# A change to a kernel

A Trainium2 kernel in raw Bass. Each change is traced through the code before it is run; then its result is given, and at the end why.

## The inputs

From the reference program:

~~~python
kernel_name = 'mk_seq_postln_d2_jaxref_r8_107ed4'
~~~

The reference program's inputs, by name, type and shape:

~~~text
L0_attn_x: float32 [16, 256, 128]
L0_attn_W_qkv: float32 [128, 384]
L0_attn_b_qkv: float32 [384]
L0_attn_W_proj: float32 [128, 128]
L0_attn_b_proj: float32 [128]
L0_ffn_q_nw: float32 [255, 128]
L0_ffn_q_nb: float32 [255]
L0_ffn_q_w1: float32 [256, 128, 16]
L0_ffn_q_b1: float32 [256, 16]
L0_ffn_q_w2: float32 [256, 16, 128]
L0_ffn_q_b2: float32 [256, 128]
L0_ffn_k_nw: float32 [255, 128]
L0_ffn_k_nb: float32 [255]
L0_ffn_k_w1: float32 [256, 128, 16]
L0_ffn_k_b1: float32 [256, 16]
L0_ffn_k_w2: float32 [256, 16, 128]
L0_ffn_k_b2: float32 [256, 128]
L0_ffn_v_nw: float32 [255, 128]
L0_ffn_v_nb: float32 [255]
L0_ffn_v_w1: float32 [256, 128, 16]
L0_ffn_v_b1: float32 [256, 16]
L0_ffn_v_w2: float32 [256, 16, 128]
L0_ffn_v_b2: float32 [256, 128]
L0_ffn_f_nw: float32 [255, 128]
L0_ffn_f_nb: float32 [255]
L0_ffn_f_w1: float32 [256, 128, 16]
L0_ffn_f_b1: float32 [256, 16]
L0_ffn_f_w2: float32 [256, 16, 128]
L0_ffn_f_b2: float32 [256, 128]
L1_attn_Wg: float32 [128, 128]
L1_attn_bg: float32 [128]
L1_attn_Wv: float32 [128, 128]
L1_attn_bv: float32 [128]
L1_attn_Wd: float32 [128, 128]
L1_attn_bd: float32 [128]
L1_ffn_Wqkv: float32 [6, 128, 3072]
L1_ffn_q_scale: float32 [6, 64]
L1_ffn_k_scale: float32 [6, 64]
L1_ffn_Wo: float32 [6, 1024, 128]
L1_ffn_ln_g: float32 [6, 128]
L1_ffn_ln_b: float32 [6, 128]
L1_ffn_W1: float32 [6, 128, 682]
L1_ffn_b1: float32 [6, 682]
L1_ffn_W2: float32 [6, 341, 128]
L1_ffn_b2: float32 [6, 128]
~~~

## The kernel

This version passes the check below. Parts that the changes do not touch are left out, as marked.

~~~python
from contextlib import ExitStack
import numpy as np
import concourse.bass as bass
from concourse import mybir
F32 = mybir.dt.float32
BF16 = mybir.dt.bfloat16
F32R = mybir.dt.float32r
U32 = mybir.dt.uint32
I32 = mybir.dt.int32
ALU = mybir.AluOpType
ACT = mybir.ActivationFunctionType
AX_X = mybir.AxisListType.X
SEQS = 16
T = 256
D = 128
# ... lines 16 to 23 left out
A_HEADS = 16
# ... lines 25 to 33 left out
def causal_attention(nc, dram, X, rows_dram, ident):
    with ExitStack() as ctx:
        def sb(name, shape, dt=F32):
            return ctx.enter_context(nc.sbuf_tensor("a_" + name, shape, dt))
# ... lines 38 to 57 left out
        V = sb("V", [128, 2, 2, A_HEADS, 32])
# ... lines 59 to 73 left out
        banks = [ctx.enter_context(nc.psum_tensor(f"a_bank{i}", [128, 512], F32)) for i in range(8)]
# ... lines 75 to 79 left out
        def wait(eng, name, seq, per=1, part=None):
# ... lines 81 to 101 left out
        def _(sp):
# ... lines 103 to 109 left out
            for rows in rows_dram:
                for part in range(4):
                    sp.dma_start(rows.rearrange("(q p n) c -> q p (n c)", q=4, p=128)[part], zeros[:]).then_inc(s["rows_cleared"], 16)
            sp.wait_ge(s["rows_cleared"], 16 * 4 * len(rows_dram))
        @block.tensor
        def _(pe):
# ... lines 116 to 139 left out
            def score_banks(pair, mask, left, right, rows, j, left_late, right_late, par, done):
                gs = range(4) if j == 0 else range(2 * j - 2, 2 * j)
                width = 512 // len(gs)
                masked = slice(0, 128) if j == 0 or mask is mask_k else slice(128, 256)
# ... lines 144 to 148 left out
                for n, g in enumerate(gs):
                    for job, i in pair:
                        at = slice(64 * (i % 2), 64 * (i % 2) + rows)
                        mm = nc.tensor.matmul(banks[job % 4][:, width * n:width * n + width], left[at, par, 2 * g + i // 2, left_late],
                                              right[at, par, 2 * g + i // 2, right_late], start=False, stop=n == len(gs) - 1,
                                              skip_group_check=True)
                        if n == len(gs) - 1:
                            mm.then_inc(s[done], 1)
            def scores(k, par, job):
# ... lines 158 to 169 left out
                if j == 0:
                    score_banks(pair, mask_q, qs, ks, A_ROWS, j, slice(0, 128), slice(0, 128), par, "s_done")
                else:
                    score_banks(pair, mask_q, qs, ks, A_ROWS, j, slice(128, 256), slice(0, 256), par, "s_done")
            def scores_turned(p, was, job):
# ... lines 175 to 184 left out
                if j == 0:
                    score_banks(pair, mask_k, ks, qs, A_AUG, j, slice(128, 256), slice(128, 256), was, "st_done")
                else:
                    score_banks(pair, mask_k, ks, qs, A_AUG, j, slice(0, 128), slice(0, 256), was, "st_done")
            def attend(t, par, G):
# ... lines 190 to 197 left out
                bank, at = banks[6 + G // 2], 256 * (G % 2)
                for tile in range(2):
                    for i in range(4):
                        rhs = PTa[:, par, i, G, :] if tile == 0 else PTb[:, par, i, G, :]
                        mm = nc.tensor.matmul(bank[32 * i:32 * i + 32, at + 128 * tile:at + 256], V[:, par, tile, 4 * G + i, :], rhs,
                                              start=tile == 0, stop=tile == 1, skip_group_check=True)
                mm.then_inc(s["pv_done"], 1)
            def values_turned(t, gp):
# ... lines 206 to 208 left out
                for tile in range(2):
                    for g in range(2):
                        at = 256 * tile + 128 * g
                        mm = nc.tensor.transpose(banks[6 + gp][:, at:at + 128], raw[:, gp, 256 * g + 128 * tile:256 * g + 128 * tile + 128],
# ... lines 213 to 289 left out
        def _(act):
            act.wait_ge(s["bias_done"], 1)
            act.wait_ge(s["memset_done"], 5)
            def first_piece(k, job):
# ... lines 294 to 297 left out
                for g in range(2):
                    G = 2 * (job % 4) + g
# ... lines 300 to 302 left out
            def second_piece(k, job):
# ... lines 304 to 310 left out
                nc.scalar.activation(second[:, job % 2, :], rest[:, job % 2, :], ACT.Copy, scale=later[:, job // 4, 1:2])\
# ... lines 312 to 322 left out
            def take_values(t, gp):
# ... lines 324 to 327 left out
                nc.scalar.activation(raw[:, gp, :], banks[6 + gp][:], ACT.Copy).then_inc(s["raw_ready"], 1)
            def take_turned_back(t):
# ... lines 330 to 333 left out
                nc.scalar.activation(yT[:], banks[6][:, 0:T], ACT.Copy).then_inc(s["yt_ready"], 1)
# ... lines 335 to 361 left out
        def _(pool):
            nc.gpsimd.memset(eps[:], 1e-5).then_inc(s["memset_done"], 1)
            nc.gpsimd.memset(mean_w[:], 1.0 / 128).then_inc(s["memset_done"], 1)
            nc.gpsimd.memset(V[:], 0.0).then_inc(s["memset_done"], 1)
            pool.wait_ge(s["memset_done"], 3)
            nc.gpsimd.memset(V[:, :, :, :, A_DH:A_DH + 1], 1.0).then_inc(s["memset_done"], 1)
# ... lines 368 to 395 left out
        def _(dve):
# ... lines 397 to 400 left out
            def rest_of(k, job):
# ... lines 402 to 408 left out
                for g in range(2):
                    G = 2 * (job % 4) + g
                    cols = slice(256 * g, 256 * g + 256)
# ... lines 412 to 414 left out
            def values(k, par):
# ... lines 416 to 419 left out
                nc.vector.tensor_tensor(V[:, par, :, :, 0:A_DH], banks[4][:, 0:256].rearrange("p (t h d) -> p t h d", t=2, d=A_DH),
# ... lines 421 to 451 left out
            def normalised(t, gp):
                if not live(t):
                    return
                wait(dve, "turned_done", t, 2, gp + 1)
                if gp == 0:
                    wait(dve, "back_done", t - 1)
                turned = banks[6 + gp][:].rearrange("p (t h c) -> p t h c", t=2, c=32)
                nc.vector.reciprocal(rden[:, gp], turned[:, :, :, A_DH]).then_inc(s["rden_ready"], 1)
                wait(dve, "rden_ready", t, 2, gp + 1)
                nc.vector.tensor_tensor(y[:, :, 8 * gp:8 * gp + 8, :], turned[:, :, :, 0:A_DH],
                                        rden[:, gp].unsqueeze(3).to_broadcast([128, 2, 8, A_DH]), ALU.mult).then_inc(s["y_ready"], 1)
# ... lines 463 to 496 left out
            def slot(k, par):
# ... lines 498 to 508 left out
                normalised(t, 0)
                rest_of(k, 6)
                rest_of(k, 7)
                normalised(t, 1)
# ... lines 513 to 556 left out
CHUNKS = 32
CHUNK_LEAVES = LEAVES // CHUNKS
SLOTS = 64
SG = 4
SGROUPS = SLOTS // SG
NT = SEQS * T // 128
PIECES = 3
BROWS = CHUNK_LEAVES * (PIECES + 1)
ROW = D + BROWS // 2
SRING = 2
# ... lines 567 to 573 left out
def standardise(nc, dram, X, XN, ident):
    with ExitStack() as ctx:
        def sb(name, shape, dt=F32):
            return ctx.enter_context(nc.sbuf_tensor("n_" + name, shape, dt))
# ... lines 578 to 585 left out
        ps = ctx.enter_context(nc.psum_tensor("n_ps", [128, 2, 512], F32))
# ... lines 587 to 666 left out
def routed_feed_forwards(nc, dram, src, modules, act_func, rows_dram, out_dram, scattered, gathered, bias_dram, table, pos):
    with ExitStack() as ctx:
        n_mod = len(modules)
        tag = modules[0][0]
        def sb(name, shape, dt=F32):
            return ctx.enter_context(nc.sbuf_tensor(f"{tag}_{name}", shape, dt))
# ... lines 673 to 716 left out
        rows = sb("rows", [128, NT, ROW])
# ... lines 718 to 730 left out
        py = ctx.enter_context(nc.psum_tensor(f"{tag}_ps_y", [128, 512], F32))
# ... lines 732 to 741 left out
        def leaf_rows(m):
            first = CHUNK_LEAVES * PIECES
            return slice(32 * m, 32 * m + first), slice(32 * m + first, 32 * m + 32)
# ... lines 745 to 759 left out
        def _(sp):
# ... lines 761 to 769 left out
            def load_weights(m):
                name, _, half = modules[m]
                quarter = CHUNKS // 4
                for part in range(4):
                    at = CHUNKS * half + quarter * part
                    sp.dma_start(table[:, at:at + quarter, :], dram[name + "_w"][:, quarter * part:quarter * part + quarter, :])\
# ... lines 776 to 811 left out
        def _(pe):
            pe.wait_ge(s["consts_in"], 16 * len(consts))
            pe.wait_ge(s["memset_done"], 5)
            def build_rows(k):
                if k >= 2:
                    pe.wait_ge(s["rows_ready"], k - 1)
                for t in range(4):
                    at = 512 * k + 128 * t
                    mm = nc.tensor.transpose(ph[:, k % 2, 128 * t:128 * t + 128], src[:, at:at + 128], ident[:])
# ... lines 821 to 854 left out
            def turn(q, u):
                r, at = u // 2 % SRING, SG * (u % 2)
# ... lines 857 to 861 left out
                for j in range(SG):
                    nc.tensor.transpose(px[:, 128 * j:128 * j + 128], xrow[:, r, at + j, 0:D], ident[:])
                for j in range(SG):
                    mm = nc.tensor.matmul(pl[0:BROWS, 128 * j:128 * j + 128], xrow[:, r, at + j, D:ROW].bitcast(BF16), ident_b[:],
                                          start=True, stop=True)
                mm.then_inc(s["xt_done"], 1)
            def hidden(q, u):
# ... lines 869 to 874 left out
                for j in range(SG):
                    cols = slice(128 * j, 128 * j + 128)
                    nc.tensor.matmul(ph[:, u % 2, cols], W1[:, u % 2, j, :], xT[:, u % 2, cols], start=j == 0, stop=False,
                                     skip_group_check=True)
                for j in range(SG):
                    cols = slice(128 * j, 128 * j + 128)
# ... lines 881 to 883 left out
            def second(q, u, packed):
# ... lines 885 to 887 left out
                for j in range(SG):
                    cols = slice(128 * j, 128 * j + 128)
                    w = table[:, bass.ds(field(packed, j), 1), 128:256].rearrange("p o n -> p (o n)")
                    nc.tensor.matmul(py[:, cols], hm[:, u % 2, cols], w, start=j == 0, stop=False, skip_group_check=True)
                for j in range(SG):
                    cols = slice(128 * j, 128 * j + 128)
# ... lines 894 to 924 left out
        def _(act):
            w = CHUNKS + BROWS
            def rows_taken(k):
                act.wait_ge(s["rows_done"], k + 1)
                nc.scalar.activation(rows[:, 4 * k:4 * k + 4, 0:D], ph[:, k % 2, :].rearrange("p (t d) -> p t d", d=D), ACT.Copy)\
                    .then_inc(s["rows_ready"], 1)
            def token_onehots(m, g):
# ... lines 932 to 936 left out
                nc.scalar.activation(oc[:, :, 4 * g:4 * g + 4].rearrange("p c t -> p t c"), tiles[:, :, 0:CHUNKS], ACT.Copy)\
                    .then_inc(s["oc_ready"], 1)
                nc.scalar.activation(mod8[:, 4 * g:4 * g + 4, :], tiles[:, :, CHUNKS:], ACT.Copy).then_inc(s["oc_ready"], 1)
            def turned(q, u):
# ... lines 941 to 943 left out
                nc.scalar.activation(xT[:, u % 2, :], px[:], ACT.Copy).then_inc(s["xt_ready"], 1)
                if not isinstance(q, int) or q >= 4:
                    act.wait_ge(s["out_done"], q - 3)
                nc.scalar.activation(ohT[:, u, :], pl[0:BROWS, :], ACT.Copy).then_inc(s["oh_ready"], 1)
# ... lines 948 to 952 left out
            def outputs(q, u):
                act.wait_ge(s["out_done"], q + 1)
                k, odd = u // 2, u % 2
                if odd == 0 and (not isinstance(q, int) or q >= 4):
                    quad = q // UNROLL if isinstance(q, int) else (q - u) // UNROLL
                    act.wait_ge(s[f"y_out{k}"], 16 * quad)
                nc.scalar.activation(yrow[:, k, 512 * odd:512 * odd + 512], py[:], ACT.Copy).then_inc(s["y_ready"], 1)
# ... lines 960 to 964 left out
            def step(q, u):
                if live(q):
                    turned(q, u)
# ... lines 968 to 973 left out
        def _(pool):
# ... lines 975 to 995 left out
            def scatter(m):
# ... lines 997 to 1001 left out
                nc.gpsimd.tensor_copy(rows[:, :, D:ROW].bitcast(BF16), mod8[:]).then_inc(s["mod_ready"], 1)
                pool.wait_ge(s["mod_ready"], m + 2)
                pool.wait_ge(s["pos_ready"], m + 2)
                for t in range(NT):
                    nc.gpsimd.indirect_dma_start(rows_dram[m], bass.IndirectOffsetOnAxis(ap=pos[:, m, t:t + 1], axis=0),
                                                 rows[:, t, :], None).then_inc(scattered[m], 16)
# ... lines 1008 to 1024 left out
        def _(dve):
# ... lines 1026 to 1046 left out
            def positions(m):
                for h in range(2):
                    dve.wait_ge(s["cnt_done"], 2 * m + h + 1)
                    half = slice(16 * h, 16 * h + 16)
# ... lines 1051 to 1138 left out
def leaf_attention(nc, dram, XN, Q, K, V, v_dram, pos, v_arrived):
    with ExitStack() as ctx:
        def sb(name, shape, dt=F32):
            return ctx.enter_context(nc.sbuf_tensor("t_" + name, shape, dt))
# ... lines 1143 to 1164 left out
        def _(pool):
            gather_rows(nc, V, v_dram, pos, 2, v_arrived)
# ... lines 1167 to 1169 left out
        def _(pe):
            pe.wait_ge(s["ident_in"], 16)
            def turned(k):
                if k >= 2:
                    pe.wait_ge(s["qk_ready"], k - 1)
                for n, rows in enumerate((Q, K)):
                    for t in range(2):
                        at = 256 * n + 128 * t
                        mm = nc.tensor.transpose(ps_qk[:, k % 2, at:at + 128], rows[:, 2 * k + t, :], ident[:])
# ... lines 1179 to 1188 left out
            def weights_turned(k):
# ... lines 1190 to 1192 left out
                for tq in range(2):
                    for tk in range(2):
                        at = T * tk + 128 * tq
                        mm = nc.tensor.transpose(ps_t[:, k % 2, at:at + 128], Pn[:, k % 2, tq, 128 * tk:128 * tk + 128], ident[:])
                mm.then_inc(s["pt_done"], 1)
            def attend(k):
# ... lines 1199 to 1202 left out
                for t in range(2):
                    mm = nc.tensor.matmul(ps_o[:, k % 2, 0:T], V[:, 2 * k + t, :], PT[:, k % 2, t, :], start=t == 0, stop=t == 1)
                mm.then_inc(s["o_done"], 1)
            for i in range(SEQS + 3):
                if i < SEQS:
                    turned(i)
# ... lines 1209 to 1215 left out
        def _(act):
            def turned(k):
# ... lines 1218 to 1220 left out
                nc.scalar.activation(QK[:, k % 2, :], ps_qk[:, k % 2, :], ACT.Copy).then_inc(s["qk_ready"], 1)
# ... lines 1222 to 1228 left out
            def weights_turned(k):
# ... lines 1230 to 1232 left out
                nc.scalar.activation(PT[:, k % 2].rearrange("p a t -> p (a t)"), ps_t[:, k % 2, :], ACT.Copy).then_inc(s["pt_ready"], 1)
            for i in range(SEQS + 2):
                if i < SEQS:
                    turned(i)
# ... lines 1237 to 1241 left out
        def _(dve):
# ... lines 1243 to 1250 left out
            def normalised(k):
                dve.wait_ge(s["p_ready"], 2 * k + 2)
                nc.vector.reciprocal(rden[:, k % 2], den[:, k % 2]).then_inc(s["rden_ready"], 1)
                dve.wait_ge(s["rden_ready"], k + 1)
                if k >= 2:
                    dve.wait_ge(s["pt_done"], k - 1)
                for t in range(2):
                    nc.vector.tensor_scalar(Pn[:, k % 2, t, :], P[:, k % 2, t, :], rden[:, k % 2, t:t + 1], None, ALU.mult)\
                        .then_inc(s["pn_ready"], 1)
# ... lines 1260 to 1263 left out
            for i in range(SEQS + 3):
                if 1 <= i < SEQS + 1:
                    maxima(i - 1)
                if 1 <= i < SEQS + 1:
                    normalised(i - 1)
                if i >= 3:
                    residual(i - 3)
def add_and_norm(nc, dram, X, Y, tag, ident, leaf=None, out=None, s_out=None):
    with ExitStack() as ctx:
        def sb(name, shape, dt=F32):
            return ctx.enter_context(nc.sbuf_tensor(f"{tag}_{name}", shape, dt))
# ... lines 1275 to 1281 left out
        ps = ctx.enter_context(nc.psum_tensor(f"{tag}_ps", [128, 2, 512], F32))
        ps_var = ctx.enter_context(nc.psum_tensor(f"{tag}_var", [128, 2, 512], F32))
        ps_rstd = ctx.enter_context(nc.psum_tensor(f"{tag}_spread", [128, 2, 512], F32))
        names = "memset_done turned presum r_ready mean_done xc_ready xsq_ready var_done std_ready rstd_ready spread_done x_ready".split()
# ... lines 1286 to 1303 left out
        def _(pe):
            pe.wait_ge(s["memset_done"], 2)
            def turned(b):
# ... lines 1307 to 1311 left out
                mm.then_inc(s["turned"], 1)
# ... lines 1313 to 1333 left out
            for i in range(NB + 4):
                if leaf is not None and i < NB:
                    turned(i)
# ... lines 1337 to 1376 left out
        def _(dve):
# ... lines 1378 to 1380 left out
            def summed(b):
                dve.wait_ge(s["turned"], b + 1)
# ... lines 1383 to 1413 left out
def fast_feedforward_block(nc, dram, X, rows_dram, out_dram, scattered, gathered, arrived, bias_dram, ident):
    with ExitStack() as ctx:
        XN = ctx.enter_context(nc.sbuf_tensor("b_XN", [128, SEQS * T], F32))
        Q = ctx.enter_context(nc.sbuf_tensor("b_Q", [128, NT, D], F32))[:]
        table = ctx.enter_context(nc.sbuf_tensor("b_table", [128, 2 * CHUNKS, 256], F32))[:]
        pos = ctx.enter_context(nc.sbuf_tensor("b_pos", [128, 3, NT], U32))
        half = CHUNKS // 2
        K = table[:, 0:half, :].rearrange("p c (a d) -> p (c a) d", d=D)
        V = table[:, half:CHUNKS, :].rearrange("p c (a d) -> p (c a) d", d=D)
        standardise(nc, dram, X, XN, ident)
        routed_feed_forwards(nc, dram, XN, [("q", Q, 1), ("k", K, 0), ("v", V, 1)], ACT.Relu, rows_dram, out_dram,
                             scattered[0:3], gathered, bias_dram[0:3], table, pos)
        leaf_attention(nc, dram, XN, Q, K, V, out_dram[2], pos, arrived[0])
# ... lines 1427 to 1473 left out
def gated_scan(nc, dram, X, X0, W_whole, s_w, ident, W, bias):
    with ExitStack() as ctx:
        def sb(name, shape, dt=F32):
            return ctx.enter_context(nc.sbuf_tensor("c_" + name, shape, dt))
# ... lines 1478 to 1488 left out
        ps = ctx.enter_context(nc.psum_tensor("c_gates", [128, GATE_BANKS, 512], F32))
# ... lines 1490 to 1584 left out
        def _(dve):
            def scanned(b):
# ... lines 1587 to 1595 left out
                for half in range(2):
                    cols = slice(T * half, T * half + T)
# ... lines 1598 to 1632 left out
HEADS = 16
DH = 64
WIN = 32
INNER = HEADS * DH
HP = HEADS // 2
# ... lines 1638 to 1640 left out
HEAD_COLS = HP * DH
# ... lines 1642 to 1646 left out
def local_attention_layers(nc, dram, X, XM, W_whole, s_w):
    with ExitStack() as ctx:
        def sb(name, shape, dt=F32):
            return ctx.enter_context(nc.sbuf_tensor(name, shape, dt))
# ... lines 1651 to 1653 left out
        Wo = sb("d_Wo", [128, HP, 128])
        W1a = sb("d_W1a", [128, HID])
        W1g = sb("d_W1g", [128, HID])
        W2 = sb("d_W2", [128, HCH, 128])
        vecs_n = sb("d_vecs_n", [128, 2])
        vecs_g = sb("d_vecs_g", [128, HCH])
        vecs_a = sb("d_vecs_a", [128, HCH + 1])
        qkscale = sb("d_qkscale", [128, 2, DH])
        rot_const = sb("d_rot_const", [128, 2, 2, 2, DH])
        rot = sb("d_rot", [128, 2, 2, 2, DH])
        mask = sb("d_mask", [128, DH], BF16)
        mask_rows = sb("d_mask_rows", [128, 2, 128], BF16)
        ident = sb("d_ident", [128, 128])
        centre = sb("d_centre", [128, 128])
        eps = sb("d_eps", [128, 1])
        preload = sb("d_preload", [128, 3])
        xs = sb("d_xs", [128, 128])
        xs_large = sb("d_xs_large", [128, 128])
        xs_rest = sb("d_xs_rest", [128, 128])
        xs_high = sb("d_xs_high", [128, 2, 128], F32R)
        xs_low = sb("d_xs_low", [128, 2, 128], F32R)
        sq = sb("d_sq", [128, 2, INNER])
        rs = sb("d_rs", [128, 2, INNER])
        rc = sb("d_rc", [128, 2, 2, INNER])
        ss = sb("d_ss", [128, 2, HEADS])
        length = sb("d_length", [128, 2, HEADS])
        norm = sb("d_norm", [128, 2, HEADS])
        inv = sb("d_inv", [128, 2, 2, HEADS])
        QT = sb("d_QT", [128, HP, 128])
        KT = sb("d_KT", [128, HP, WIN + 256])
        sc = sb("d_sc", [128, 2, HP, DH])
        mx = sb("d_mx", [128, HEADS])
        P = sb("d_P", [128, HP, 2, DH])
        den = sb("d_den", [128, HEADS])
        rden = sb("d_rden", [128, HEADS])
# ... lines 1689 to 1695 stand in the diff
        std = sb("d_std", [128, 1])
        rstd = sb("d_rstd", [128, 1])
        xh = sb("d_xh", [128, 128])
        xn = sb("d_xn", [128, 2, 128])
        G = sb("d_G", [128, HCH, 128])
        H = sb("d_H", [128, HCH, 128])
        pair = [ctx.enter_context(nc.psum_tensor(f"d_pair{i}", [128, 2, 512], F32)) for i in range(4)]
        k_pair, q_pair, v_pair, kt_pair, qt_pair, s_pair, pt_pair, o_pair = (pair[i] for i in (3, 2, 2, 2, 0, 1, 0, 0))
        proj_bank, down_bank, centred_bank = pair[1][:, 0, :], pair[1][:, 0, :], pair[1][:, 1, :]
        gate_bank, up_bank = pair[2][:, 1, :], pair[3][:, 0, :]
        names = """w_in wo_in w1a_in w1g_in w2_in vecs_n_in vecs_g_in vecs_a_in qks_in consts_in memset_done tables
            w_cut w_high w_split xs_ready xs_large xs_rest xs_high xs_split
            q0_done q1_done k0_done k1_done v0_done v1_done rq0_ready rq1_ready rk0_ready rk1_ready sq0_ready sq1_ready sk0_ready sk1_ready
            ssq_ready ssk_ready len_ready norm_ready inv_ready addq_ready addk_ready finq_ready fink_ready
            tq_done tk_done qt_ready kt_ready s_done mx_ready sc_ready p_ready den_ready rden_ready pt_done pt_ready
            v0_ready v1_ready vw_in0 vw_in1 pn_ready pv_done ot_ready proj_done xm_ready xs2_ready
            mean_done xsq_ready std_ready rstd_ready xh_ready xht_done xn_ready upa_done upg_done g_ready h_ready down_done x_ready
            sqrt_loaded gelu_loaded exp_loaded gate_pe gate_pool gate_sp""".split()
        s = {n: ctx.enter_context(nc.semaphore("d_" + n)) for n in names}
        ctx.callback(clear_semaphores, nc, s)
        def wait(eng, name, t, ahead=0, per=1, part=None):
            tile = t.k + ahead
            if isinstance(tile, int) and not 0 <= tile < TILES:
                return
            eng.wait_ge(s[name], tile * per + (per if part is None else part) + (X_READY_AHEAD if name == "x_ready" else 0))
        class Tile:
            def __init__(self, l, b, par, behind):
                shift = (par - behind) // 2
                self.k = l * 32 + b * 2 + par - behind
                self.par = (par - behind) % 2
                self.b, self.l = (b + shift if shift else b), l
                if isinstance(self.b, int) and self.b < 0:
# ... lines 1728 to 1791 left out
        def columns(stream, t, shift=0):
            lo = PAD + 128 * t.par - shift
            return stream[:, t.b, lo:lo + 128]
        def heads(flat):
            return flat.rearrange("p (h d) -> p h d", d=DH)
        def flat_pair(ps):
            return ps[:].rearrange("p a n -> p (a n)")
        block = ctx.enter_context(nc.Block())
        @block.sync
        def _(sp):
            sp.dma_start(ident[:], dram["ident"]).then_inc(s["consts_in"], 16)
            sp.dma_start(rot_const[:], dram["rotary"]).then_inc(s["consts_in"], 16)
            sp.dma_start(mask[:], dram["window_mask"]).then_inc(s["consts_in"], 16)
            sp.dma_start(mask_rows[:], dram["window_rows"]).then_inc(s["consts_in"], 16)
            sp.dma_start(centre[:], dram["centre"]).then_inc(s["consts_in"], 16)
            def of_layer(name, l):
                return dram[name][bass.ds(l, 1)]
            def load_projections(l):
                if isinstance(l, int) and l == 0:
                    sp.wait_ge(s_w, 16)
                    sp.sem_inc(s["w_in"], 16)
                else:
                    sp.dma_start(W_whole[:], of_layer("Wqkv", l).rearrange("o p c n -> p (o c) n")).then_inc(s["w_in"], 16)
                sp.dma_start(qkscale[:], of_layer("qk_scale", l).rearrange("o a d -> (o a d)").partition_broadcast(128)
                             .rearrange("p (a d) -> p a d", a=2)).then_inc(s["qks_in"], 16)
            def spread(t):
                if not t.live:
                    return
                wait(sp, "v0_ready", t)
                sp.sem_inc(s["gate_sp"], 1)
                wait(sp, "v1_ready", t)
                sp.sem_inc(s["gate_sp"], 1)
                wait(sp, "pv_done", t, -2)
                sp.sem_inc(s["gate_sp"], 1)
                done = s[f"vw_in{t.par}"]
                for odd in range(2):
                    at = 64 * odd
                    if t.par == 1:
# ... lines 1830 to 1837 stand in the diff
                if t.live and t.first:
                    sp.wait_ge(s["w_split"], W_CHUNKS * t.l + W_CHUNKS)
                    sp.sem_inc(s["gate_sp"], 1)
                    sp.wait_ge(s["tables"], 8 * t.l + 8)
                    sp.sem_inc(s["gate_sp"], 1)
                    load_projections(t.l + 1)
                t = tile(3)
                if t.live and t.first:
                    wait(sp, "proj_done", t, -1)
                    sp.sem_inc(s["gate_sp"], 1)
                    sp.dma_start(Wo[:], of_layer("Wo", t.l).rearrange("o (h p) n -> p (o h) n", p=128)).then_inc(s["wo_in"], 16)
                t = tile(4)
                if t.live and t.first:
                    wait(sp, "xn_ready", t, -1)
                    sp.sem_inc(s["gate_sp"], 1)
                    sp.dma_start(vecs_n[:], of_layer("vecs_n", t.l).rearrange("o p n -> p (o n)")).then_inc(s["vecs_n_in"], 16)
                    wait(sp, "upg_done", t, -1)
                    sp.sem_inc(s["gate_sp"], 1)
                    sp.dma_start(W1g[:], of_layer("W1", t.l)[:, :, HID:].rearrange("o p n -> p (o n)")).then_inc(s["w1g_in"], 16)
                t = tile(5)
                if t.live and t.first:
                    wait(sp, "upa_done", t, -1)
                    sp.sem_inc(s["gate_sp"], 1)
                    sp.dma_start(W1a[:], of_layer("W1", t.l)[:, :, 0:HID].rearrange("o p n -> p (o n)")).then_inc(s["w1a_in"], 16)
                    wait(sp, "g_ready", t, -1, HCH)
                    sp.sem_inc(s["gate_sp"], 1)
                    sp.dma_start(vecs_g[:], of_layer("vecs_g", t.l).rearrange("o p n -> p (o n)")).then_inc(s["vecs_g_in"], 16)
                    wait(sp, "down_done", t, -1)
                    sp.sem_inc(s["gate_sp"], 1)
                    sp.dma_start(W2[:], of_layer("W2", t.l).rearrange("o p c n -> p (o c) n")).then_inc(s["w2_in"], 16)
                    wait(sp, "x_ready", t, -1)
                    sp.sem_inc(s["gate_sp"], 1)
                    sp.dma_start(vecs_a[:], of_layer("vecs_a", t.l).rearrange("o p n -> p (o n)")).then_inc(s["vecs_a_in"], 16)
# ... lines 1871 to 1875 left out
        def _(pe):
# ... lines 1877 to 1921 left out
            def turn(ps, source, done):
                for hp in range(HP):
                    mm = nc.tensor.transpose(ps[:, hp // 4, (hp % 4) * 128:(hp % 4) * 128 + 128], source(hp), ident[:])
                mm.then_inc(s[done], 1)
            def queries_turned(t):
                if not t.live:
                    return
                wait(pe, "finq_ready", t)
                wait(pe, "ot_ready", t, -2)
                if t.edge:
                    wait(pe, "qt_ready", t, -1)
                turn(qt_pair, lambda hp: rc[:, t.par, 0, hp * 128:hp * 128 + 128], "tq_done")
            def keys_turned(t):
                if not t.live:
                    return
                wait(pe, "fink_ready", t)
                wait(pe, "sq0_ready", t, 1)
                wait(pe, "v1_ready", t)
                if t.edge:
                    wait(pe, "v0_ready", t)
                    wait(pe, "kt_ready", t, -1)
                turn(kt_pair, lambda hp: rc[:, t.par, 1, hp * 128:hp * 128 + 128], "tk_done")
            def scores(t):
                if not t.live:
                    return
                wait(pe, "kt_ready", t)
                wait(pe, "qt_ready", t)
                wait(pe, "xm_ready", t, -2)
                wait(pe, "xn_ready", t, -3)
                if t.edge:
                    wait(pe, "sc_ready", t, -1)
                pe.sem_inc(s["gate_pe"], 1)
                for odd in range(2):
                    half = slice(64 * odd, 64 * odd + 64)
                    nc.tensor.matmul(s_pair[:, odd, :], mask_rows[half, t.par, :], mask[half, :].unsqueeze(1).to_broadcast([64, HP, DH]),
                                     start=True, stop=False, skip_group_check=True)
                at = 128 * t.par
                for hp in range(HP):
                    for odd in range(2):
# ... lines 1961 to 1967 stand in the diff
                mm.then_inc(s["s_done"], 1)
            def probabilities_turned(t):
                if not t.live:
                    return
                wait(pe, "pn_ready", t)
                wait(pe, "qt_ready", t, 1)
# ... lines 1974 to 1996 stand in the diff
                if not t.live:
                    return
                if t.first:
                    pe.wait_ge(s["wo_in"], 16 * t.l + 16)
                wait(pe, "ot_ready", t)
                wait(pe, "x_ready", t, -3)
                if t.edge:
# ... lines 2004 to 2010 stand in the diff
                    return
                wait(pe, "xs2_ready", t, per=2)
                wait(pe, "sc_ready", t, 2)
                if t.edge:
                    wait(pe, "xh_ready", t, -1)
                nc.tensor.matmul(centred_bank[:, 0:128], xs2[:], centre[:], start=True, stop=True).then_inc(s["mean_done"], 1)
            def normalised_turned(t):
                if not t.live:
                    return
                wait(pe, "xh_ready", t)
                nc.tensor.transpose(centred_bank[:, 128:256], xh[:], ident[:]).then_inc(s["xht_done"], 1)
            def hidden(t, W1, ps, done):
                for c in range(HCH):
                    mm = nc.tensor.matmul(ps[0:HROWS[c], 128 * c:128 * c + 128], W1[:, 128 * c:128 * c + HROWS[c]], xn[:, t.par, :],
                                          start=True, stop=True)
                mm.then_inc(s[done], 1)
            def hidden_up(t):
                if not t.live:
                    return
                if t.first:
                    pe.wait_ge(s["w1a_in"], 16 * t.l + 16)
                wait(pe, "xn_ready", t)
                wait(pe, "sk0_ready", t, 5)
                if t.edge:
                    wait(pe, "h_ready", t, -1, HCH)
                hidden(t, W1a, up_bank, "upa_done")
            def hidden_gate(t):
                if not t.live:
                    return
                if t.first:
                    pe.wait_ge(s["w1g_in"], 16 * t.l + 16)
                wait(pe, "xn_ready", t)
# ... lines 2043 to 2080 left out
        def _(act):
# ... lines 2082 to 2098 left out
            def take_queries_turned(t):
# ... lines 2100 to 2103 left out
                nc.scalar.activation(QT[:].rearrange("p h t -> p (h t)"), flat_pair(qt_pair), ACT.Copy).then_inc(s["qt_ready"], 1)
            def take_keys_turned(t):
# ... lines 2106 to 2108 left out
                wait(act, "s_done", t, -1)
                at = WIN + 128 * t.par
                nc.scalar.activation(KT[:, :, at:at + 128], kt_pair[:].rearrange("p a (h t) -> p (a h) t", t=128), ACT.Copy)\
                    .then_inc(s["kt_ready"], 1)
            def load_exp(t):
                if not t.live:
                    return
                nc.scalar.activation(preload[:, 2:3], eps[:], ACT.Exp).then_inc(s["exp_loaded"], 1)
            def exponentials(t):
                if not t.live:
                    return
                wait(act, "sc_ready", t)
                wait(act, "pt_done", t, -1)
                wait(act, "den_ready", t, -1)
                for odd in range(2):
                    ins = nc.scalar.activation(P[:, :, odd, :], sc[:, odd, :, :], ACT.Exp, scale=8.0)
                ins.then_inc(s["p_ready"], 1)
            def take_values(t, j):
                if not t.live:
                    return
                wait(act, f"v{j}_done", t)
                wait(act, "pv_done", t, -2)
                wait_earlier_spread(act, t)
                nc.scalar.activation(V[:, t.par, j, :], v_pair[:, j, :], ACT.Copy).then_inc(s[f"v{j}_ready"], 1)
            def take_probabilities_turned(t):
                if not t.live:
                    return
                wait(act, "pt_done", t)
                wait(act, "pv_done", t, -1)
                nc.scalar.activation(PT[:].rearrange("p h t -> p (h t)"), flat_pair(pt_pair), ACT.Copy).then_inc(s["pt_ready"], 1)
            def take_attention_turned(t):
                if not t.live:
# ... lines 2141 to 2147 stand in the diff
                wait(act, "mean_done", t)
                wait(act, "std_ready", t, -1)
                nc.scalar.activation(xsq[:], centred_bank[:, 0:128], ACT.Square, accum_out=xsq_sum[:]).then_inc(s["xsq_ready"], 1)
            def load_sqrt(t):
                if not t.live:
                    return
                nc.scalar.activation(preload[:, 0:1], eps[:], ACT.Sqrt).then_inc(s["sqrt_loaded"], 1)
            def deviation(t):
                if not t.live:
                    return
                wait(act, "xsq_ready", t)
                wait(act, "rstd_ready", t, -1)
                nc.scalar.activation(std[:], xsq_sum[:], ACT.Sqrt, bias=eps[:, 0:1], scale=1.0 / 128).then_inc(s["std_ready"], 1)
            def normalised(t):
                if not t.live:
                    return
                if t.first:
                    act.wait_ge(s["vecs_n_in"], 16 * t.l + 16)
                wait(act, "xht_done", t)
                wait(act, "upa_done", t, -2)
                wait(act, "upg_done", t, -2)
                nc.scalar.activation(xn[:, t.par, :], centred_bank[:, 128:256], ACT.Identity, bias=vecs_n[:, 1:2], scale=vecs_n[:, 0:1]).then_inc(s["xn_ready"], 1)
            def gate(t):
                if not t.live:
                    return
                nc.scalar.activation(preload[:, 1:2], eps[:], ACT.Gelu).then_inc(s["gelu_loaded"], 1)
                if t.first:
                    act.wait_ge(s["vecs_g_in"], 16 * t.l + 16)
                wait(act, "upg_done", t)
                wait(act, "h_ready", t, -1, HCH)
                for c in range(HCH):
                    r = HROWS[c]
                    nc.scalar.activation(G[0:r, c, :], gate_bank[0:r, 128 * c:128 * c + 128], ACT.Gelu,
                                         bias=vecs_g[0:r, c:c + 1]).then_inc(s["g_ready"], 1)
            def slot(tile):
# ... lines 2183 to 2195 left out
                normalised(tile(5))
# ... lines 2197 to 2202 left out
        def _(pool):
            nc.gpsimd.memset(eps[:], 1e-5).then_inc(s["memset_done"], 1)
            nc.gpsimd.memset(KT[:, :, 0:WIN], 0.0).then_inc(s["memset_done"], 1)
            nc.gpsimd.memset(X[:, :, 0:PAD], 0.0).then_inc(s["memset_done"], 1)
            nc.gpsimd.memset(XM[:, :, 0:PAD], 0.0).then_inc(s["memset_done"], 1)
            nc.gpsimd.memset(VW[:, 0, 0, :], 0.0).then_inc(s["memset_done"], 1)
            pool.wait_ge(s["memset_done"], 5)
            def two_halves(t, target, source, ready):
                for half in range(2):
# ... lines 2212 to 2214 left out
                    rows = slice(64 * half, 64 * half + 64)
                    nc.gpsimd.tensor_copy(target[rows], columns(source, t, half)[rows]).then_inc(s[ready], 1)
# ... lines 2217 to 2236 left out
            def add_sine_part(t, half, qk):
# ... lines 2238 to 2243 left out
                halves = lambda flat: flat.rearrange("p (h a d) -> p h a d", a=2, d=DH // 2)
# ... lines 2245 to 2247 left out
            def unit_length(t, half, qk):
# ... lines 2249 to 2254 left out
                nc.gpsimd.tensor_tensor(heads(rc[:, t.par, half, :]), heads(rc[:, t.par, half, :]),
                                        inv[:, t.par, half, :].unsqueeze(2).to_broadcast([128, HEADS, DH]), ALU.mult)\
# ... lines 2257 to 2277 left out
        def _(dve):
# ... lines 2279 to 2306 left out
            def rotated(t, half, qk, j):
# ... lines 2308 to 2315 left out
                cols = slice(512 * j, 512 * j + 512)
                for cs, target in ((0, rc[:, t.par, half, cols]), (1, rs[:, half, cols])):
                    ins = nc.vector.tensor_tensor(heads(target), heads(ps[:, j, :]),
                                                  rot[:, t.par, half, cs, :].unsqueeze(1).to_broadcast([128, HP, DH]), ALU.mult)
# ... lines 2320 to 2336 left out
            def row_maxima(t):
# ... lines 2338 to 2341 left out
                nc.vector.tensor_reduce(mx[:], s_pair[:].rearrange("p a (h n) -> p (a h) n", n=DH), AX_X, ALU.max)\
                    .then_inc(s["mx_ready"], 1)
            def centred_scores(t):
# ... lines 2345 to 2348 left out
                nc.vector.tensor_tensor(sc[:].rearrange("p a h n -> p (a h) n"), s_pair[:].rearrange("p a (h n) -> p (a h) n", n=DH),
                                        mx[:].unsqueeze(2).to_broadcast([128, HEADS, DH]), ALU.subtract)\
                    .then_inc(s["sc_ready"], 1)
            def denominators(t):
                if not t.live:
                    return
                wait(dve, "p_ready", t)
                nc.vector.tensor_reduce(den[:], P[:].rearrange("p h a d -> p (h a) d"), AX_X, ALU.add).then_inc(s["den_ready"], 1)
                wait(dve, "den_ready", t)
                nc.vector.reciprocal(rden[:], den[:]).then_inc(s["rden_ready"], 1)
            def normalised(t):
                if not t.live:
                    return
                wait(dve, "rden_ready", t)
                probabilities = P[:].rearrange("p h a d -> p (h a) d")
                nc.vector.tensor_tensor(probabilities, probabilities, rden[:].unsqueeze(2).to_broadcast([128, HEADS, DH]), ALU.mult)\
                    .then_inc(s["pn_ready"], 1)
            def add_attention(t):
# ... lines 2367 to 2369 left out
                nc.vector.tensor_tensor(columns(XM, t), columns(X, t), proj_bank[:, 0:128], ALU.add).then_inc(s["xm_ready"], 1)
# ... lines 2371 to 2374 left out
                nc.vector.reciprocal(rstd[:], std[:]).then_inc(s["rstd_ready"], 1)
                wait(dve, "rstd_ready", t)
                wait(dve, "xht_done", t, -1)
                nc.vector.tensor_scalar(xh[:], centred_bank[:, 0:128], rstd[:, 0:1], None, ALU.mult).then_inc(s["xh_ready"], 1)
            def gated(t):
                if not t.live:
                    return
                dve.wait_ge(s["vecs_a_in"], 16 * t.l + 16)
                wait(dve, "upa_done", t)
                wait(dve, "down_done", t, -1)
                for c in range(HCH):
                    r = HROWS[c]
                    wait(dve, "g_ready", t, 0, HCH, c + 1)
                    nc.vector.scalar_tensor_tensor(H[0:r, c, :], up_bank[0:r, 128 * c:128 * c + 128], vecs_a[0:r, c:c + 1],
                                                   G[0:r, c, :], ALU.add, ALU.mult).then_inc(s["h_ready"], 1)
            def add_feed_forward(t):
                if not t.live:
                    return
                wait(dve, "down_done", t)
                wait(dve, "xm_ready", t)
                nc.vector.scalar_tensor_tensor(columns(X, t), down_bank[:, 0:128], vecs_a[:, HCH:HCH + 1], columns(XM, t), ALU.add, ALU.add)\
                    .then_inc(s["x_ready"], 1)
            def slot(tile):
                add_attention(tile(4))
                rotated(tile(1), 1, "k", 1)
                squared_lengths(tile(1), 1, "k")
                squared_lengths(tile(1), 0, "q")
                gated(tile(6))
                split_weights(tile(1), ("v1",))
                row_maxima(tile(2))
                inverse_lengths(tile(1))
                centred_scores(tile(2))
# ... lines 2407 to 2419 stand in the diff
    inv_freq = (np.float32(1.0) / np.float32(10000.0) ** (half / np.float32(DH))).astype(np.float32)
    t = np.arange(T, dtype=np.float32)
    freqs = t[:, None] * inv_freq[None, :]
    freqs = np.concatenate([freqs, freqs], -1)
    base = (half + np.float32(0.4 * DH)) / np.float32(1.4 * DH)
    power = (t - T // 2) / np.float32(WIN // 2)
    scale = base[None, :] ** power[:, None]
    scale = np.concatenate([scale, scale], -1).astype(np.float32)
    cos, sin = np.cos(freqs), np.sin(freqs)
    sign = np.where(np.arange(DH) < DH // 2, 1.0, -1.0).astype(np.float32)
    rotary = np.zeros((128, 2, 2, 2, DH), np.float32)
    for par in range(2):
        rows = slice(128 * par, 128 * par + 128)
        for half_, s in ((0, scale), (1, np.float32(1.0) / scale)):
            rotary[:, par, half_, 0] = cos[rows] * s[rows]
            rotary[:, par, half_, 1] = sin[rows] * sign * s[rows]
    query = np.arange(WIN)[:, None]
    slot = np.arange(2 * WIN)[None, :]
    seen = (slot >= query) & (slot <= query + WIN)
    first = seen & (slot >= WIN)
    mask = np.tile(np.where(np.concatenate([seen, first]), 0.0, -1e30), (2, 1)).astype(mybir.dt.np(BF16))
    tokens = np.arange(128)
    row_of = np.stack([tokens % WIN + np.where(tokens < WIN, WIN, 0), tokens % WIN])
    rows = np.tile((np.arange(2 * WIN)[:, None, None] == row_of[None]).astype(np.float32), (2, 1, 1)).astype(mybir.dt.np(BF16))
    centre = np.eye(128, dtype=np.float32) - np.float32(1.0 / 128)
    return {"ident": np.eye(128, dtype=np.float32), "rotary": rotary, "window_mask": mask, "window_rows": rows, "centre": centre}
def layouts_d(i):
    a = lambda n: np.asarray(i["L1_ffn_" + n])
    w = a("Wqkv").reshape(LAYERS, D, 3, 2, 512)
    v = a("Wqkv").reshape(LAYERS, D, 3, HP, 2, DH)[:, :, 2].transpose(0, 1, 3, 2, 4).reshape(LAYERS, D, 2, HEAD_COLS)
    chunks = {"q0": w[:, :, 0, 0], "q1": w[:, :, 0, 1], "k0": w[:, :, 1, 0], "k1": w[:, :, 1, 1], "v0": v[:, :, 0], "v1": v[:, :, 1]}
    one_more = lambda x: np.concatenate([x, x[:1]])
    out = {"Wqkv": one_more(np.stack([chunks[n] for n in CHUNK_OF], 2))}
    out["qk_scale"] = one_more(np.stack([a("q_scale"), a("k_scale")], 1))
    out["Wo"] = a("Wo")
# ... lines 2455 to 2515 left out
~~~

## The check

Each version is built for the chip and then run in the instruction-level simulator with its race detector on. The run must end, and the outputs must be finite and agree with the reference within bounds. A version can fail by a data race, a semaphore race, a deadlock, NaN or inf, wrong values, a read of memory that it has not written, or a refusal by the build. The simulator fills memory that was never written with NaN and refuses most reads of bytes that still belong to an earlier tile.

## Change 1, to the kernel above

~~~diff
--- before.py
+++ after.py
@@ -1689,7 +1689,7 @@
         PT = sb("d_PT", [128, HP, 128])
         V = sb("d_V", [128, 2, 2, HEAD_COLS])
         VW = sb("d_VW", [128, 2, 4, HEAD_COLS])
-        OT = sb("d_OT", [128, HP, 128])
+        OT = sb("d_OT", [128, 2, HP, DH])
         xs2 = sb("d_xs2", [128, 128])
         xsq = sb("d_xsq", [128, 128])
         xsq_sum = sb("d_xsq_sum", [128, 1])
@@ -1830,8 +1830,8 @@
                         sp.dma_start(VW[at:at + 32, 1, 0, :], V[96:128, 0, odd, :]).then_inc(done, 16)
                     sp.dma_start(VW[at + 32:at + 64, t.par, 0, :], V[0:32, t.par, odd, :]).then_inc(done, 16)
                     sp.dma_start(VW[at:at + 64, t.par, 2, :], V[32:96, t.par, odd, :]).then_inc(done, 16)
-                sp.dma_start(VW[64:128, t.par, 1, :], V[0:64, t.par, 1, :]).then_inc(done, 16)
-                sp.dma_start(VW[0:64, t.par, 3, :], V[64:128, t.par, 0, :]).then_inc(done, 16)
+                sp.dma_start(VW[64:128, t.par, 1, :], V[0:64, t.par, 0, :]).then_inc(done, 16)
+                sp.dma_start(VW[0:64, t.par, 3, :], V[64:128, t.par, 1, :]).then_inc(done, 16)
             def slot(tile):
                 spread(tile(2))
                 t = tile(2)
@@ -1961,7 +1961,7 @@
                         rows = slice(64 * odd, 64 * odd + 64)
                         for w in range(4):
                             mm = nc.tensor.matmul(
-                                s_pair[WIN * w:WIN * w + WIN, odd, hp * DH:hp * DH + DH],
+                                s_pair[WIN * w:WIN * w + WIN, odd ^ (w & 1), hp * DH:hp * DH + DH],
                                 QT[rows, hp, WIN * w:WIN * w + WIN],
                                 KT[rows, hp, at + WIN * w:at + WIN * w + 2 * WIN], start=False, stop=hp == HP - 1,
                                 skip_group_check=True)
@@ -1974,23 +1974,24 @@
                 if t.edge:
                     wait(pe, "ot_ready", t, -1)
                 turn(pt_pair, lambda hp: P[:, hp, :, :].rearrange("p a d -> p (a d)"), "pt_done")
-            def window_values(t, w, odd):
-                if (w, odd) in ((1, 0), (3, 1)):
-                    return V[64 * odd:64 * odd + 64, t.par, odd, :]
-                return VW[64 * odd:64 * odd + 64, t.par, w, :]
+            def window_values(t, w, half):
+                rows = slice(64 * half, 64 * half + 64)
+                if (w, half) in ((1, 0), (3, 1)):
+                    return V[rows, t.par, 1 - half, :]
+                return VW[rows, t.par, w, :]
             def attend(t):
                 if not t.live:
                     return
                 wait_spread(pe, t)
                 wait(pe, "pt_ready", t)
                 pe.sem_inc(s["gate_pe"], 1)
-                turned = flat_pair(o_pair)
                 for hp in range(HP):
                     for w in range(4):
-                        for odd in range(2):
-                            rows = slice(64 * odd, 64 * odd + 64)
-                            at = 128 * hp + WIN * w
-                            mm = nc.tensor.matmul(turned[rows, at:at + WIN], window_values(t, w, odd)[:, hp * DH:hp * DH + DH],
+                        for half in range(2):
+                            rows = slice(64 * half, 64 * half + 64)
+                            odd = half ^ (w & 1)
+                            at = DH * hp + WIN * (w // 2)
+                            mm = nc.tensor.matmul(o_pair[64 * odd:64 * odd + 64, w & 1, at:at + WIN], window_values(t, w, half)[:, hp * DH:hp * DH + DH],
                                                   PT[rows, hp, WIN * w:WIN * w + WIN], start=True, stop=True)
                 mm.then_inc(s["pv_done"], 1)
             def project(t):
@@ -2004,7 +2005,7 @@
                     wait(pe, "sc_ready", t, 1)
                     wait(pe, "xm_ready", t, -1)
                 for hp in range(HP):
-                    mm = nc.tensor.matmul(proj_bank[:, 0:128], Wo[:, hp, :], OT[:, hp, :], start=hp == 0, stop=hp == HP - 1)
+                    mm = nc.tensor.matmul(proj_bank[:, 0:128], Wo[:, hp, :], OT[:, :, hp, :].rearrange("p b (c q) -> p c b q", q=WIN), start=hp == 0, stop=hp == HP - 1)
                 mm.then_inc(s["proj_done"], 1)
             def centred(t):
                 if not t.live:
@@ -2141,7 +2142,7 @@
                     return
                 wait(act, "pv_done", t)
                 wait(act, "proj_done", t, -1)
-                nc.scalar.activation(OT[:].rearrange("p h t -> p (h t)"), flat_pair(o_pair), ACT.Copy).then_inc(s["ot_ready"], 1)
+                nc.scalar.activation(OT[:].rearrange("p b h t -> p (b h t)"), flat_pair(o_pair), ACT.Copy).then_inc(s["ot_ready"], 1)
             def squares_centred(t):
                 if not t.live:
                     return
@@ -2407,13 +2408,13 @@
                 split_weights(tile(0), ("q1", "k0", "q0", "k1"))
                 tables(tile(0))
                 rotated(tile(0), 0, "q", 1)
-                denominators(tile(2))
-                normalised(tile(2))
                 add_feed_forward(tile(6))
                 rotated(tile(0), 0, "q", 0)
                 layernorm(tile(4))
                 split_weights(tile(0), ("v0",))
                 rotated(tile(0), 1, "k", 0)
+                denominators(tile(2))
+                normalised(tile(2))
             run_by_layer(dve, slot)
 def constants():
     half = np.arange(0, DH, 2, dtype=np.float32)
~~~

### Trace

1. The hunks in order:
   - OT becomes `[128, 2, HP, DH]`, again 1024 fp32 per partition.
   - The spread DMAs into VW slots 1 and 3 swap the head parity they read from V.
   - The score output bank becomes `odd ^ (w & 1)` in `s_pair` (pair[1]).
   - `window_values` takes `half` and reads V with `1 - half` for windows 1 and 3.
   - `attend` writes `o_pair` (pair[0]) at partitions 64*odd, bank w & 1, column 64*hp + 32*(w//2).
   - The moving operand of `project` becomes a permuted view of OT.
   - The ACT copy into OT gets a new rearrange.
   - On DVE, `denominators(tile(2))` and `normalised(tile(2))` move to the end of the slot.

2. OT size: before, 8*128 = 1024 elements. Now, 2*8*64 = 1024. SBUF does not grow. The remaining readers and writers of OT in the printed code are the ACT copy and `project`, and both are changed.

3. Score values. For w=0, odd 0 goes to bank 0 and odd 1 to bank 1. For w=1, odd 0 goes to bank 1 and odd 1 to bank 0. w=2 is as w=0, and w=3 is as w=1. Columns hp*64 to hp*64+63 reach 512 at hp=7, one bank. Each (window, bank, hp) cell gets exactly one score product.
   - Does the mask still fit? `mask` is built with `np.tile(..., (2, 1))`, and `mask_rows` likewise, so both halves hold the same numbers and both banks receive the same mask. The swap leaves its value unchanged.
   - The bits: the two mask matmuls use start=True over 128 partitions and 512 columns, one per bank, before any score. Scores use start=False and add. The Trainium skill's PSUM page says such a write adds where the bit is set, so every score adds to its mask.

4. Row tiles in the scores. `half` gives mask 0 row tile 0 and bank 0, and mask 1 row tile 64 and bank 1. The first scores are odd=0, w=0 (row tile 0, bank 0, quadrant 0), then odd=0, w=1 (row tile 0, bank 1, quadrant 1). Mask 1 wrote that bank and quadrant from row tile 64. Could the two overlap?
   - The PSUM page of the Trainium skill says that writes from different row tiles to one bank x quadrant can collide. Before the change each bank had one row tile throughout.
   - Among the scores themselves, (bank 0, quadrant 1) is written only by odd=1 and (bank 1, quadrant 1) only by odd=0, so no pair of scores conflicts.
   - The risk is therefore the seam after the masks. Mask 0 and mask 1 are both 512 columns on separate row groups. Score w=1 needs row group 0, which mask 0 occupies. The Trainium skill's TensorE page gives about 4 ns between such starts and says MATMULs start and end in program order.
   - Score w=0 stands between, and the w=1 score follows mask 0 on its own rows. The accumulation order is kept, but a separation in time is narrow and not guaranteed by a semaphore. The seam stays open as a possible bank conflict.
   - Later scores such as odd=1, w=1 in bank 0 come four matmuls further on, at the same kind of seam with mask 0.

5. Softmax. Does the mixed parity hurt it? `row_maxima` and `centred_scores` work per partition over (bank, hp). P takes `P[:, :, odd, :]` from `sc[:, odd, :, :]`, so its third index is now the bank. `den`, `rden` and the multiply all use `p (h a) d`. Every reduction stays within one (row, hp, bank), which is one head for that row. This closes.

6. After `turn(pt_pair, ...)`, partition 64*half + slot holds bank `half`, and the query column is in window w. Its head parity is half ^ (w & 1), which is the `odd` that `attend` computes.

7. Values. `layouts_d` transposes v so that V[token, par, j] holds parity j with columns hp*64 + d. Window w needs tokens 32w-32 to 32w+31.
   - w=0: half 0 and 1 need parity 0 and 1. The slot 0 DMAs use `V[..., odd, :]` at partition 64*odd, unchanged and matching.
   - w=1, tokens 0:64: half 0 needs parity 1 and reads V[0:64, par, 1]. Half 1 needs parity 0 and reads VW[64:128, par, 1], written from V[0:64, par, 0]. Both match.
   - w=2: slot 2, tokens 32:96, parity = half. Matches.
   - w=3, tokens 64:128: half 1 needs parity 0 and reads V[64:128, par, 0]. Half 0 needs parity 1 and reads VW[0:64, par, 3], written from V[64:128, par, 1]. Both match.

8. Are the DMAs ordered? Both parities were already read by the spread, and `spread` waits for `v0_ready` and `v1_ready` before any of them. The count of DMAs with `.then_inc(done, 16)` is unchanged, so `wait_spread` thresholds remain right. V overwrites are held by `pv_done` t-2 and `wait_earlier_spread`. No new unordered access arises.

9. `attend` outputs. For hp=0: w=0 goes to bank 0, columns 0:32; w=1 to bank 1, columns 0:32; w=2 to bank 0, columns 32:64; w=3 to bank 1, columns 32:64. For hp=7, w=3 the range is 480:512, within one bank.
   - Row tiles: in bank 0, half 0 writes partitions 0-63 and half 1 writes 64-127. In bank 1 it is half 1 at 0-63 and half 0 at 64-127. Each bank x quadrant belongs to one row tile, so no collision.
   - start=True clears bits of its quadrants only, and each output has a single matmul, so no partial sum can be lost.
   - All 64 rows x 1024 columns per parity are written: 8 hp x 4 windows x 32. The ACT copy reads no unwritten column.

10. OT and projection. `flat_pair(o_pair)` is bank-major, 512 columns each, and OT `b h t` is the same order. In `project`, OT[:, :, hp, :] with `p b (c q) -> p c b q` gives steps 32, 512, 1 and counts 2, 2, 32. Token index is 64c + 32b + q, so w = 2c + b. At w=3, c=1 and b=1, matching step 9. There are 128 moving columns against 128 output columns, in three free dims after the partition dim. That fits the 4-D operand the SBUF page describes. The mask matmul already gives a multi-dim moving operand to a flat output.

11. DVE order. The moved pair waits for `p_ready` of tile(2) and is the source of `den_ready` and `pn_ready`. Now `add_feed_forward(tile(6))`, two `rotated` calls, `layernorm(tile(4))` and `split_weights` come first. Could one of them need `pn_ready` of tile(2)?
   - `layernorm(tile(4))` needs `mean_done` and `std_ready`. `centred` waits for `xs2_ready` and for `sc_ready` of tile 4's successor by two, which `centred_scores(tile(2))` supplies earlier in the slot.
   - `add_feed_forward(tile(6))` needs `down_done(6)`, fed by `gated(tile(6))` earlier in the slot.
   - `exponentials` for the next tile waits for `den_ready` of tile(2) and `pt_done`; its scores reach DVE only in the following slot.
   - A cycle would arise, for example, if PE or ACT issued `probabilities_turned(2)` or its copy ahead of work for add_feed_forward(6), layernorm(4), q0 or k0. Those slot bodies are left out. No printed line shows a cycle, so this closes only as far as the print goes.

12. Data hazards of the move: P, `den` and `rden` are reused by the next tile only after `den_ready` and `pt_done`. The waits `den_ready` and `rden_ready` travelled with their instructions, so nothing loses its ordering.

13. Weighing. The index algebra from scores through projection is consistent, sizes and semaphore counts hold. Two risks remain: the mask-to-score seam across row tiles (step 4), a possible bank conflict, and a wait cycle with unseen PE or ACT order (step 11). Neither is established by the printed lines. The riskiest new access is the row tile 0 write to bank 1, quadrant 1 after mask 1; in-order MATMUL start and end, with score w=0 between, is what keeps it apart. The forecast is a pass, with moderate confidence.

Verdict before the run: it passes the check (chance of passing: 60 in 100).

### Result

The version passed the check. It also gave the right result on a Trainium2 chip.

## Why change 1 passed

A near version failed with a data race:

~~~text
PsumBankConflict: PSUM bank conflict (core 0): PE WRITE(d_pair0) and the earlier PE WRITE(d_pair0) both use PSUM bank 0, partitions 64-95, and nothing orders them: the earlier instruction is PE instruction #5473 and engine PE is only synchronized with PE instructions through #5402. PSUM collision: two Tensor Engine matmuls from different row tiles (stationary operands at SBUF partitions 64 and 0, tiling mode 64x64) write the same PSUM bank quadrant (partitions 64-127 and 64-127) without ordering. The PE array runs different row tiles of one tiling mode concurrently; on trn2 this is NRT error 1004 (PSUM_COLLISION) at 4 or more fp32 columns per matmul and silently wrong sums at 1-2 columns.
[cut]
~~~

From that version to this one:

~~~diff
--- before.py
+++ after.py
@@ -1690,5 +1690,5 @@
         V = sb("d_V", [128, 2, 2, HEAD_COLS])
         VW = sb("d_VW", [128, 2, 4, HEAD_COLS])
-        OT = sb("d_OT", [128, HP, 128])
+        OT = sb("d_OT", [128, 2, HP, DH])
         xs2 = sb("d_xs2", [128, 128])
         xsq = sb("d_xsq", [128, 128])
@@ -1986,5 +1986,4 @@
                 wait(pe, "pt_ready", t)
                 pe.sem_inc(s["gate_pe"], 1)
-                turned = flat_pair(o_pair)
                 for hp in range(HP):
                     for w in range(4):
@@ -1992,6 +1991,6 @@
                             rows = slice(64 * half, 64 * half + 64)
                             odd = half ^ (w & 1)
-                            at = 128 * hp + WIN * w
-                            mm = nc.tensor.matmul(turned[64 * odd:64 * odd + 64, at:at + WIN], window_values(t, w, half)[:, hp * DH:hp * DH + DH],
+                            at = DH * hp + WIN * (w // 2)
+                            mm = nc.tensor.matmul(o_pair[64 * odd:64 * odd + 64, w & 1, at:at + WIN], window_values(t, w, half)[:, hp * DH:hp * DH + DH],
                                                   PT[rows, hp, WIN * w:WIN * w + WIN], start=True, stop=True)
                 mm.then_inc(s["pv_done"], 1)
@@ -2007,5 +2006,5 @@
                     wait(pe, "xm_ready", t, -1)
                 for hp in range(HP):
-                    mm = nc.tensor.matmul(proj_bank[:, 0:128], Wo[:, hp, :], OT[:, hp, :], start=hp == 0, stop=hp == HP - 1)
+                    mm = nc.tensor.matmul(proj_bank[:, 0:128], Wo[:, hp, :], OT[:, :, hp, :].rearrange("p b (c q) -> p c b q", q=WIN), start=hp == 0, stop=hp == HP - 1)
                 mm.then_inc(s["proj_done"], 1)
             def centred(t):
@@ -2144,5 +2143,5 @@
                 wait(act, "pv_done", t)
                 wait(act, "proj_done", t, -1)
-                nc.scalar.activation(OT[:].rearrange("p h t -> p (h t)"), flat_pair(o_pair), ACT.Copy).then_inc(s["ot_ready"], 1)
+                nc.scalar.activation(OT[:].rearrange("p b h t -> p (b h t)"), flat_pair(o_pair), ACT.Copy).then_inc(s["ot_ready"], 1)
             def squares_centred(t):
                 if not t.live:
~~~

The easiest place to break is `attend`. The row tile is set by `half` (stationary and `PT` rows at 64*half), while the output partitions follow `odd = half ^ (w & 1)`. One output half therefore receives both row tiles as `w` changes.

The near version wrote `turned[64 * odd:64 * odd + 64, at:at + WIN]` with `at = 128 * hp + WIN * w`, so for hp 0 to 3 all four windows land in bank 0. Partitions 64-127 get w=0, half=1 (row tile 64) and directly afterwards w=1, half=0 (row tile 0), with no wait between. That is likely the reported pair: bank 0, partitions 64-95, stationary operands at 64 and 0, mode 64x64.

The passing line `o_pair[64 * odd:64 * odd + 64, w & 1, at:at + WIN]` selects the bank by `w & 1`. In bank b, half = odd ^ b, so each bank and partition half keeps one row tile. The rule comes from the message, and the Trainium skill's PSUM page agrees.

The scores apply `odd ^ (w & 1)` to the bank, so among themselves they keep one row tile per bank and quadrant, though not per partition half. The mask-to-score seam does mix row tiles. The mask has a 128-column stationary operand and the scores 32, so they are likely different tiling modes, outside the message's "one tiling mode".

The trace in hindsight. The forecast was right. Step 9 decided it: one row tile per bank and quadrant in `attend`, the property the near version lacks.

Step 13 is false in "in-order MATMUL start and end, with score w=0 between, is what keeps it apart". Row tiles run concurrently despite in-order issue; the near version's conflict is within one such stream. The likely protection is the differing tiling mode: 128 stationary columns for the mask, 32 for the scores.

Steps 4 and 11 left doubts open, and step 11 rested on left-out PE, ACT and layernorm lines. The pass settles both for the simulator: no conflict at the seam, no deadlock from the moved DVE calls. The chip run gave the right result too, which is evidence but not an ordering guarantee for the seam.

To carry over. When a change makes a matmul's output partitions depend on something other than its operands' row tile, list the row tiles that write each PSUM bank and quadrant. If two of one tiling mode meet without ordering, separate them by bank, as `w & 1` does here.
